# A change to a kernel

A Trainium2 kernel in raw Bass. Each change is traced through the code before it is run; then its result is given, and at the end why.

## The kernel

This version passes the check below. Parts that the changes do not touch are left out, as marked.

~~~python
from contextlib import ExitStack
import concourse.bass as bass
from concourse import mybir
def gps_layer(nc, x, src, dst, gnn_W, gnn_a, w_ql, w_qr, w_key, w_value, gate_W, gate_b, expert_W, expert_b, out):
    f32, f32r = mybir.dt.float32, mybir.dt.float32r
    f16, bf16 = mybir.dt.float16, mybir.dt.bfloat16
    i32, i16, u8 = mybir.dt.int32, mybir.dt.int16, mybir.dt.uint8
    ALU, ACT, AX = mybir.AluOpType, mybir.ActivationFunctionType, mybir.AxisListType
    P = 128
    N, D = x.shape
    E = src.shape[0]
    NE = expert_b.shape[0]
    NT = (N + P - 1) // P
    KB = D // P
    HALF = 512
    NH = D // HALF
    MB = HALF // P
# ... lines 18 to 22 left out
    NB = 7
    MERGE_Q = 9
    NTAB = 2
    CHC = 20
    NCH = EC // CHC
    TILE_CELLS = P * NT * P
    CELLS = NT * TILE_CELLS
# ... lines 30 to 36 stand in the diff
    NV = NE + 1
    NSLOT = NBLK + 2
    AT_ONCE = 3
    F32_MAX = 3.4028234e38
    QC = []
    for c in range(3):
        lo = 0 if not QC else QC[-1][0] + QC[-1][1]
        QC.append((lo, ((N - lo) // (3 - c) + 1) // 2 * 2))
# ... lines 45 to 49 left out
    with ctx:
# ... lines 51 to 63 left out
        def sem(name):
            return ctx.enter_context(nc.semaphore(name))
# ... lines 66 to 93 left out
        X = A + 6144
# ... lines 95 to 148 left out
        EX = BIG + 3 * KB * D
        gx = at("gx", EX, [P, D])
        lt_hi = at("lt_hi", EX + D, [P, KB, P], f32r)
        lt_lo = at("lt_lo", EX + 2 * D, [P, KB, P], f32r)
# ... lines 153 to 161 left out
        def gate(name, shape, dt=f32):
            nonlocal G
            words = 1
            for d in shape[1:]:
                words *= d
            if dt in (f16, bf16):
                words = (words + 1) // 2
            t = at(name, G, shape, dt)
            G += (words + 7) // 8 * 8
            assert G <= SMALL - HALF
            return t
# ... lines 173 to 196 left out
        tri2 = gate("tri2", [P, P])
# ... lines 198 to 203 left out
        YB = G
# ... lines 205 to 214 left out
        early_r = at("early_r", YB, [P, P, TE], f16)
        early_c = at("early_c", YB + P * TE // 2, [P, EARLY, TE], f16)
        early_t = gate("early_t", [P, NT, NE])
        early_s = gate("early_s", [P, NE])
        early_1 = gate("early_1", [P, NE])
        early_x = gate("early_x", [P, NE])
# ... lines 221 to 232 left out
        ident = small("ident", [P, P])
        ones = small("ones", [P, P])
# ... lines 235 to 267 left out
        early_of = small("early_of", [P, EARLY], i32)
# ... lines 269 to 274 left out
        ps = ctx.enter_context(nc.psum_tensor("ps", [P, 8, HALF], f32))
# ... lines 276 to 292 left out
        owner, first = [], {}
# ... lines 294 to 296 left out
        G_PIECES = []
        for m in range(KB):
            lo, width = m * P, D - m * P
# ... lines 300 to 304 left out
        G_TOGETHER = [(NB, NB + 1), (NB + 2, NB + 3), (NB + 4,)]
        def piece_of(row, col):
            return [i for i, (m, lo, w) in enumerate(G_PIECES) if m == col and lo <= row * P < lo + w][0]
# ... lines 308 to 323 left out
        def xt_jobs(parts):
            for part in parts:
                xt_of[part] = len(owner)
                owner.append("dve")
# ... lines 328 to 330 left out
        for t in range(NT):
            h_of[t] = len(owner)
            owner.append("act")
# ... lines 334 to 340 left out
        first["GNN"] = len(owner)
        gnn_job, tr_job = {}, {}
        def tr_jobs(t):
            tr_job[t] = len(owner)
# ... lines 345 to 361 stand in the diff
            return h_of[t] if h == 0 else first["H1"] + t
        def q_job(i, c):
# ... lines 364 to 371 left out
        s_full, s_free_act, s_free_dve = sem("s_full"), sem("s_free_act"), sem("s_free_dve")
# ... lines 373 to 400 left out
        s_xn2d = [sem(f"s_xn2d{i}") for i in range(2)]
# ... lines 402 to 406 left out
        s_bias = [sem(f"s_bias{b}") for b in range(NBIAS)]
        s_ehi, s_elo = sem("s_ehi"), sem("s_elo")
# ... lines 409 to 415 stand in the diff
        s_chain = sem("s_chain")
        s_pool = sem("s_pool")
        block = ctx.enter_context(nc.Block())
        ring_free = {2: first["T0"] + KB, 3: first["KV0"] + 4, 4: first["KV0"] + KB, 5: first["T1"] + KB,
                     6: first["KV1"] + 4, 7: first["KV1"] + KB}
# ... lines 421 to 428 stand in the diff
            if v == 1:
                return (s_elop, KB - FIRST_LO + k + 1) if k < FIRST_LO else (s_elo, k + 1)
# ... lines 431 to 437 left out
        def splits(stage, h, m):
            return SPLITS[stage, h].get(m, 0)
# ... lines 440 to 444 left out
        def _(sp):
# ... lines 446 to 485 left out
            sp.wait_ge(s_full, first["LOW"])
# ... lines 487 to 490 left out
            for h in range(NH):
                for m in range(KB):
                    for c in ROWS_AHEAD.get((h, m), []):
                        load_rows(c)
                    if h == 1 and m == 0:
                        sp.wait_ge(s_full, first["T1"] + KB)
# ... lines 497 to 502 left out
                    sp.wait_ge(s_free_dve, released(first[f"KV{h}"] + m)[1])
# ... lines 504 to 515 left out
            sp.wait_ge(s_full, XT_LAST + 1)
            for i in range(3):
                load_q(i)
            for h in range(NH):
                for t in range(NT):
                    n, w = NT * h + t, ROWS[t]
                    sp.wait_ge(*released(h_job(h, t)))
# ... lines 523 to 533 left out
            for i in range(NQ):
                for c, (lo, w) in enumerate(QC):
                    if i % 2 == 1:
                        sp.wait_ge(*released(q_job(i, c)))
                        sp.dma_start(q_d[i // 2 * P:(i // 2 + 1) * P, lo:lo + w], qs[:, c, 0:w]).then_inc(s_qs[c], 16)
                    if i == NQ - 1 and c == 0:
                        load_tile(0)
                    if i == NQ - 1 and c == 1:
                        sp.wait_ge(s_full, q_job(NQ - 2, 2) + 1)
                        load_tile(1)
                if i + 3 < NQ:
                    sp.wait_ge(s_full, q_job(i, 2) + 1)
                    load_q(i + 3)
                if i < 2 * UNITS:
                    h, r = divmod(i, UNITS)
                    sp.wait_ge(s_full, h_job(h, NT - 1) + 1)
# ... lines 550 to 555 left out
            sp.wait_ge(s_full, first["MIX"])
# ... lines 557 to 571 left out
            for t in range(NT):
# ... lines 573 to 577 left out
                for h in range(NH):
                    sp.wait_ge(*released(mix_job(t, h)))
# ... lines 580 to 583 left out
                if t + 3 < NT:
                    sp.wait_ge(s_full, mix_job(t, 1) + 1)
# ... lines 586 to 604 left out
            for t in range(NT + 1):
# ... lines 606 to 612 left out
                if t + 3 < NT:
                    load_target(t + 3)
# ... lines 615 to 624 stand in the diff
                    i = t - 1
                    sp.wait_ge(s_xn2, NT + i + 1)
                    sp.dma_start(xn2_d[i * P:i * P + ROWS[i], :], xn2[0:ROWS[i], i % 2, :]).then_inc(s_xn2d[i % 2], 16)
# ... lines 628 to 632 left out
            for i in range(2):
                sp.wait_ge(s_x2s[i], 16 * (NT // 2))
                sp.wait_ge(s_xn2d[i], 16 * (NT // 2))
            load_expert(2, range(LT2_ROW))
            sp.wait_ge(s_bounds, 1)
            first_block = [0, EARLY] + [sp.value_load(bounds[0:1, e:e + 1], min_val=EARLY + 1, max_val=NBLK) for e in range(1, NE + 1)]
# ... lines 639 to 641 left out
            sp.wait_ge(s_mm, EARLY * 3)
# ... lines 643 to 655 left out
        def _(pool):
            nc.gpsimd.memset(ident[:, :], 0.0).then_inc(s_pool, 1)
            nc.gpsimd.memset(ones[:, :], 1.0).then_inc(s_const, 1)
            pool.wait_ge(s_pool, 1)
            nc.gpsimd.affine_select(out=ident[:, :], in_=ident[:, :], compare_op=ALU.not_equal, fill=1.0,
# ... lines 661 to 667 left out
            pool.wait_ge(s_full, NB)
# ... lines 669 to 675 left out
            for j in range(EC):
                i, before = j % NTAB, j // NTAB
                if j % CHC == 0:
                    pool.wait_ge(s_pos, j // CHC + 1)
                if before > 0:
                    pool.wait_ge(s_scat[i], 16 * before)
# ... lines 682 to 685 left out
            for t in range(NT):
                pool.wait_ge(s_full, 1 + q_job(MERGE_Q + t // 2, t % 2))
                a, b = (cnt_d[i][t * TILE_CELLS:(t + 1) * TILE_CELLS, :].rearrange("(p c) o -> p (c o)", p=P) for i in range(NTAB))
                pool.dma_start(a, b, accum_op=ALU.add, max_dma_last_dim=4 * NT * P).then_inc(s_both, 16)
            def sum_tiles(t):
                pool.wait_ge(s_att, t + 1)
                if t >= 2:
                    pool.wait_ge(s_full, gnn_job[t - 2] + 3)
                if t == 0:
                    pool.wait_ge(s_full, first["GNN"])
# ... lines 696 to 705 left out
            def gather_early(i):
                nc.gpsimd.indirect_dma_start(out=gx[:, :], out_offset=None, in_=xn2_d[0:TE * P, :],
# ... lines 708 to 713 stand in the diff
                if t + 1 < NT:
                    sum_tiles(t + 1)
                if t == 1:
                    nc.gpsimd.iota(io_mid[:, :, :], [[1, P], [0, NT]], base=0, channel_multiplier=0,
                                   allow_small_or_imprecise_dtypes=True).then_inc(s_iom, 1)
                    nc.gpsimd.iota(io_slot[:, :, :], [[1, NSLOT], [0, 2 * NT]], base=0, channel_multiplier=0,
# ... lines 720 to 726 stand in the diff
                    nc.gpsimd.affine_select(out=tri2[:, :], in_=tri2[:, :], compare_op=ALU.is_ge, fill=1.0,
                                            base=0, pattern=[[-1, P]], channel_multiplier=1).then_inc(s_tri2, 1)
                    nc.gpsimd.iota(tok[:, :], [[P, NT]], base=0, channel_multiplier=1,
# ... lines 730 to 740 stand in the diff
                for k in rows:
                    pool.wait_ge(s_ehi, KB * v + k + 1)
                    nc.gpsimd.tensor_tensor(e_lo[v % NLO][k][:, :], e_raw[v % NLO][k][:, :], e_hi[v % 2][:, k, :].bitcast(f32),
                                            ALU.subtract).then_inc(s_elop, 1)
            chosen_lo(0, range(FIRST_LO, KB))
            for i in range(2):
                pool.wait_ge(s_xn2d[i], 16 * (NT // 2))
# ... lines 748 to 756 left out
            G.tensor_scalar(last_b[:, :], g_cum[:, :], EARLY - 1.0, None, ALU.add)
            step(G.tensor_tensor(pad_n[:, :], g_pos[:, 0, :], last_p[:, :], ALU.subtract))
            step(G.tensor_scalar(pad_n[:, :], pad_n[:, :], EARLY * P - MID, -1.0, ALU.is_ge, ALU.mult))
# ... lines 760 to 762 left out
            def gather_rows(index):
                nc.gpsimd.indirect_dma_start(out=gx[:, :], out_offset=None, in_=xn2_d,
                                             in_offset=bass.IndirectOffsetOnAxis(ap=index, axis=0)).then_inc(s_gx, 16)
            pool.wait_ge(s_tr, 2 * EARLY)
            gather_rows(tok_of[:, EARLY:EARLY + 1])
# ... lines 768 to 774 left out
            blocks = pool.value_load(bounds[0:1, NE:NE + 1], min_val=EARLY + NE, max_val=NBLK)
            chosen_lo(1, range(FIRST_LO))
            pool.wait_ge(s_tr, 2 * EARLY + 2)
            gather_rows(tok_of[:, EARLY + 1:EARLY + 2])
# ... lines 779 to 793 left out
            with pool.Fori(EARLY, blocks) as i:
                pool.wait_ge(s_tr, i * 2 + 4)
                nc.gpsimd.tensor_copy(tok_now[:, :], tok_of[:, bass.ds(i + 2, 1)]).then_inc(s_tok, 1)
                pool.wait_ge(s_tok, i - (EARLY - 1))
# ... lines 798 to 814 left out
        def _(act):
            def split_hi(u):
                c, r = divmod(u, UNITS)
                act.wait_ge(s_raw[u % 2], 16 * (u // 2 + 1))
                if c >= 2 and r == 0 and c in ring_free:
                    act.wait_ge(s_full, ring_free[c])
                nc.scalar.copy(w_hi[c % 2][:, 2 * r:2 * r + 2, :], w_raw[:, u % 2]).then_inc(s_whi, 1)
            def evac(n, dst_ap, rows=P, cols=HALF):
                act.wait_ge(s_full, n + 1)
# ... lines 824 to 831 left out
            for t in range(NT):
                act.wait_ge(s_var, t + 1)
                nc.scalar.activation(sdx[0:ROWS[t], t % 2:t % 2 + 1], mvx[0:ROWS[t], t % 2, 1:2], ACT.Sqrt).then_inc(s_sd, 1)
                for p, (lo, hi) in enumerate(XN_PARTS[t]):
                    act.wait_ge(s_xn, XN_COUNT[t] + p + 1)
                    nc.scalar.copy(xn_hi[0:ROWS[t], t, lo:hi], acc[0:ROWS[t], t, lo:hi]).then_inc(s_xhi, 1)
# ... lines 838 to 850 left out
            for h in range(NH):
                for m in range(KB):
                    if h == 1 and m == 0:
                        act.wait_ge(s_full, first["KV0"] + KB)
# ... lines 855 to 862 left out
            def xt_high(parts):
                for t, g in parts:
                    w = ROWS[t]
                    n = xt_of[(t, g)]
                    act.wait_ge(s_full, n + 1)
                    nc.scalar.copy(xt_hi[:, MB * g:MB * g + MB, t * P:t * P + w],
                                   ps[:, n % NB, :].rearrange("p (b c) -> p b c", c=P)[:, :, 0:w]).then_inc(s_hi, 1)
# ... lines 870 to 907 left out
            for t in range(NT):
# ... lines 909 to 915 left out
                if t == NT - 1:
                    act.wait_ge(s_full, mix_job(NT - 3, 1) + 1)
# ... lines 918 to 920 left out
            def nodes_out(i):
# ... lines 922 to 925 left out
                for h in range(NH):
                    n = gnn_half(i, h)
                    act.wait_ge(s_full, n + 1)
                    c = slice(h * HALF, (h + 1) * HALF)
                    nc.scalar.activation(hneg[0:w, c], ps[0:w, n % NB, :], ACT.Exp, scale=rsum[0:w, i:i + 1])
                    nc.scalar.activation(hp[0:w, i % 2, c], ps[0:w, n % NB, :], ACT.Copy, bias=1.0,
                                         scale=rsum[0:w, i:i + 1]).then_inc(s_free_act, 1)
            def gate_in(i):
# ... lines 934 to 936 left out
                for g in range(2):
                    n = tr_job[i] + g
                    act.wait_ge(s_full, n + 1)
                    nc.scalar.copy(xg[:, i % 2, MB * g:MB * g + MB, 0:w],
                                   ps[:, n % NB, :].rearrange("p (b c) -> p b c", c=P)[:, :, 0:w]).then_inc(s_free_act, 1)
            for t in range(NT + 1):
                if 1 <= t < NT:
                    act.wait_ge(s_att, t + 1)
                    if t >= 2:
                        act.wait_ge(s_full, gnn_job[t - 2] + 3)
# ... lines 947 to 954 left out
                    gate_in(t - 4)
            def expert_hi(e, rows):
# ... lines 957 to 966 stand in the diff
            expert_hi(0, range(0, 1))
            gate_in(NT - 2)
# ... lines 969 to 975 stand in the diff
            act.wait_ge(s_gate_used, NT)
            for g in range(2):
                block_hi(1, g, lt2_hi)
            for i in range(2):
                act.wait_ge(s_x2s[i], 16 * (NT // 2))
                act.wait_ge(s_xn2d[i], 16 * (NT // 2))
# ... lines 982 to 987 left out
            first_block = [0, EARLY] + [act.value_load(bounds[0:1, e:e + 1], min_val=EARLY + 1, max_val=NBLK) for e in range(1, NE + 1)]
            act.wait_ge(s_mm, 3)
            for g in range(2):
                block_hi(EARLY, g)
# ... lines 992 to 998 left out
            for i in range(EARLY):
                left_weighed(i)
            for v in range(1, NV):
# ... lines 1002 to 1004 left out
                with act.Fori(first_block[v], first_block[v + 1]) as i:
                    if v == NV - 1:
                        left_weighed(i)
                    for h in range(NH):
                        act.wait_ge(s_mm, i * 3 + (2 + h))
                        block_hi(i + 1, h)
# ... lines 1011 to 1015 left out
        def _(dve):
            chained = [0]
            def link(i):
                chained[0] += 1
                i.then_inc(s_chain, 1)
                dve.wait_ge(s_chain, chained[0])
# ... lines 1022 to 1027 left out
            def evac_lo(n, dst_ap, src_ap, hi_ap):
                hi_count[0] += 1
                dve.wait_ge(s_hi, hi_count[0])
                nc.vector.tensor_tensor(dst_ap, src_ap, hi_ap.bitcast(f32), ALU.subtract).then_inc(s_free_dve, 1)
# ... lines 1032 to 1073 left out
            def gram_lo(i):
                m, lo, w = G_PIECES[i]
# ... lines 1076 to 1087 left out
            for i, keys in enumerate(LOW_BANKS):
                n, w = first["LOW"] + 2 * i + 1, len(keys) * P
                dve.wait_ge(s_full, n + 1)
                nc.vector.tensor_copy(gl_lo[:, LOWER[keys[0]]:LOWER[keys[0]] + w], ps[:, n % NB, 0:w]).then_inc(s_free_dve, 1)
# ... lines 1092 to 1111 left out
            for h in range(NH):
# ... lines 1113 to 1123 left out
                for m in range(KB):
# ... lines 1125 to 1134 left out
                    dve.wait_ge(s_full, n + 1)
# ... lines 1136 to 1138 left out
                    nc.vector.tensor_copy(kv_out[:, m % 4], ps[:, n % NB, :]).then_inc(s_free_dve, 1)
# ... lines 1140 to 1160 left out
            for h in range(NH):
                for t in range(NT):
                    w, n = ROWS[t], NT * h + t
                    c = slice(h * HALF, (h + 1) * HALF)
                    dve.wait_ge(*released(h_job(h, t)))
# ... lines 1166 to 1181 left out
            def q_product(j):
                i, c = divmod(j, 3)
                if i % 2 == 1:
                    n, w = q_job(i, c), QC[c][1]
                    dve.wait_ge(s_full, n + 1)
                    dve.wait_ge(s_free_act, released(q_job(i - 1, c))[1])
                    V.tensor_tensor(qs[:, c, 0:w], ps[:, n % NB, 0:w], qs[:, c, 0:w], ALU.mult).then_inc(s_free_dve, 1)
# ... lines 1189 to 1202 left out
            def scores(t):
                z = att[t % 2][:, :, :]
                dve.wait_ge(s_alb[t % 2], 16 * (t // 2 + 1))
                if t == 1:
                    dve.wait_ge(s_full, first["GNN"])
# ... lines 1208 to 1228 left out
            def mix_add(j):
# ... lines 1230 to 1232 left out
                dve.wait_ge(s_full, n + 1)
                nc.vector.tensor_tensor(xm[0:w, j % 2, :], ps[0:w, n % NB, :], xm[0:w, j % 2, :], ALU.add).then_inc(s_free_dve, 1)
# ... lines 1235 to 1272 left out
            eb = slice(0, TE)
            def early_choice():
                dve.wait_ge(s_tri2, 5)
                V.memset(sc[:, TE:NT, :], 0.0)
                V.memset(g_ends[:, :], 0.0)
                V.memset(bounds[:, 0:1], EARLY)
                V.memset(rest[:, :, :], 1.0)
                V.memset(spot[:, :, :], 0.0)
                link(V.tensor_scalar(valid[:, :], tok[:, :], float(N), None, ALU.is_lt))
                link(V.scalar_tensor_tensor(tokv[:, :], tok[:, :], 1.0, valid[:, :], ALU.add, ALU.mult))
                V.tensor_copy(tokv16[:, :], tokv[:, :])
                dve.wait_ge(s_gate_used, TE)
                link(V.tensor_tensor(sc[:, eb, :], gps[:, eb, :], over_tiles(gb[:, :], TE), ALU.add))
# ... lines 1286 to 1293 stand in the diff
                link(V.tensor_reduce(early_m[:, :], early_1[:, :], AX.X, ALU.max))
                V.tensor_scalar(early_e[:, :], early_m[:, :], -1.0, float(NE), ALU.mult, ALU.add).then_inc(s_early, 1)
# ... lines 1296 to 1302 stand in the diff
                link(V.scalar_tensor_tensor(early_i[:, :], early_q[:, :], EARLY * P - MID, early_n[:, :], ALU.is_lt, ALU.mult))
                link(V.tensor_scalar(early_h[:, :], early_q[:, :], P - MID, None, ALU.is_ge))
                link(V.scalar_tensor_tensor(early_l[:, :], early_h[:, :], -float(P), early_q[:, :], ALU.mult, ALU.add))
                link(V.tensor_tensor(early_r[:, :, :], io_mid[:, :, eb], early_l[:, :].unsqueeze(1).to_broadcast([P, P, TE]), ALU.is_equal))
                link(V.tensor_tensor(early_k[:, :], early_i[:, :], tokv[:, eb], ALU.mult))
# ... lines 1308 to 1315 stand in the diff
                for c in range(2):
                    link(V.tensor_tensor(g_prod[:, c, eb, :], g_pick[:, c, eb, :], early_t[:, eb, :], ALU.mult))
                link(V.tensor_reduce(spot[:, :, eb], g_prod[:, :, eb, :], AX.X, ALU.add))
                link(V.tensor_scalar(rest[:, :, eb], spot[:, :, eb], -1.0, 1.0, ALU.mult, ALU.add))
                link(V.tensor_tensor(spot[:, :, eb], spot[:, :, eb], early_q[:, :].unsqueeze(1).to_broadcast([P, 2, TE]), ALU.mult))
            for t in range(NT + 2):
                if 1 <= t < NT:
                    att_split(t)
                if 2 <= t < NT + 2:
# ... lines 1325 to 1327 left out
                    dve.wait_ge(s_full, n + 1)
                    rs = rsum[0:w, i:i + 1]
# ... lines 1330 to 1339 stand in the diff
                    pieces = [(NH - 1, slice(0, D))] if i < NT - 1 else [(h, slice(h * HALF, (h + 1) * HALF)) for h in range(NH)]
                    x2v = x_in[0:w, i % 2, :]
                    for h, c in pieces:
                        hv = hp[0:w, i % 2, c]
                        dve.wait_ge(s_free_act, released(gnn_half(i, h))[1])
                        link(nc.vector.scalar_tensor_tensor(hv, hneg[0:w, c], 1.0, hv, ALU.min, ALU.max))
                        dve.wait_ge(s_mx[i % 2], 16 * (i // 2 + 1))
                        last = nc.vector.scalar_tensor_tensor(x2v[:, c], hv, -1.0, x2v[:, c], ALU.add, ALU.add)
# ... lines 1348 to 1354 stand in the diff
                    weights(t + 1)
                if 2 <= t < NT + 2:
# ... lines 1357 to 1367 left out
                    if i >= 2:
                        dve.wait_ge(s_full, tr_job[i - 2] + 2)
# ... lines 1370 to 1388 stand in the diff
            S = sc[:, :, :]
            w = ROWS[-1]
            V.tensor_tensor(sc[:, TE:NT - 1, :], gps[:, TE:NT - 1, :], over_tiles(gb[:, :], NT - 1 - TE), ALU.add)
            link(V.tensor_tensor(sc[0:w, NT - 1, :], gps[0:w, NT - 1, :], gb[0:w, :], ALU.add))
            choose(slice(TE, NT))
# ... lines 1394 to 1400 left out
            link(V.scalar_tensor_tensor(g_run[:, :, :], g_run[:, :, :], EARLY * P - 1.0 - MID, over_ends(g_ends[:, 0:NE]),
# ... lines 1402 to 1407 left out
            V.tensor_scalar(bounds[:, 1:NE + 1], g_cum[:, :], float(EARLY), None, ALU.add).then_inc(s_bounds, 1)
# ... lines 1409 to 1411 left out
            for g in range(2):
                block_lo(1, g, lt2_hi, lt2_lo)
# ... lines 1414 to 1512 left out
        def _(pe):
            def bank_free(n):
                if n >= NB:
                    pe.wait_ge(*released(n - NB))
# ... lines 1517 to 1522 left out
            def gram_piece(i, t):
                m, lo, w = G_PIECES[i]
# ... lines 1525 to 1528 left out
                if t == NT - 1:
                    last.then_inc(s_full, 1)
            for t in range(NT):
                for i in range(NB):
                    m, lo, w = G_PIECES[i]
# ... lines 1534 to 1550 left out
            for i, keys in enumerate(LOW_BANKS):
                for part, (g, n) in enumerate(((gu_hi, first["LOW"] + 2 * i), (gu_lo, first["LOW"] + 2 * i + 1))):
                    bank_free(n)
                    pe.wait_ge(s_free_dve, released(first["G"] + max(piece_of(row, col) for row, col in keys))[1])
# ... lines 1555 to 1559 left out
                    last.then_inc(s_full, 1)
# ... lines 1561 to 1566 left out
            for h in range(NH):
                c = 3 * h
                chunk_ready(c)
                if h == 0:
                    pe.wait_ge(*released(first["LOW"] - 1))
                for j, m in enumerate(T_ORDER):
                    n = first[f"T{h}"] + j
                    if h == 0 and j == 1:
                        for x in (1, 2):
                            pe.wait_ge(*released(first["T0"] - x))
# ... lines 1577 to 1579 left out
                    last.then_inc(s_full, 1)
                for m in range(KB):
# ... lines 1582 to 1587 left out
                    for j, k in enumerate(T_ORDER):
                        if m == 0:
                            pe.wait_ge(*released(first[f"T{h}"] + j))
                        last = three(ps[:, n % NB, :], w_hi[c % 2][:, k, col:col + P], w_lo[c % 2][:, k, col:col + P],
                                     t_hi[:, k, :], t_lo[:, k, :], j, KB - 1)
                    last.then_inc(s_full, 1)
            def transposes(n, tile, g, w):
# ... lines 1595 to 1597 left out
                last.then_inc(s_full, 1)
# ... lines 1599 to 1604 left out
            def nodes_times(h, t):
                c, n, w = C_W + h, h_job(h, t), ROWS[t]
                bank_free(n)
                if h == 0:
                    pe.wait_ge(*released(xt_of[(t, 1)]))
# ... lines 1610 to 1614 left out
                last.then_inc(s_full, 1)
# ... lines 1616 to 1621 left out
            for i, c in Q_SEQ:
                lo, w = QC[c]
# ... lines 1624 to 1626 left out
                for k in range(KB):
                    last = three(ps[:, n % NB, 0:w], q_hi[i % 3][:, k, :], q_lo[i % 3][:, k, :],
                                 xt_hi[:, k, lo:lo + w], xt_lo[:, k, lo:lo + w], k, KB - 1)
                last.then_inc(s_full, 1)
            pe.wait_ge(s_kvlo, 2 * UNITS)
            for t in range(NT):
                w, i = ROWS[t], NQ + t
                pe.wait_ge(s_qlo, i + 1)
                for h in range(NH):
                    n = mix_job(t, h)
                    bank_free(n)
                    for k in range(KB):
                        last = three(ps[0:w, n % NB, :], q_hi[i % 3][:, k, 0:w], q_lo[i % 3][:, k, 0:w],
                                     w_hi[h][:, k, :], w_lo[h][:, k, :], k, KB - 1)
                    last.then_inc(s_full, 1)
            def gate(i):
                w = ROWS[i]
                if i == 0:
                    pe.wait_ge(s_gw, 32)
                pe.wait_ge(*released(tr_job[i] + 1))
                for k in range(KB):
                    last = nc.tensor.matmul(ps[0:w, 7, i * NE:(i + 1) * NE], xg[:, i % 2, k, 0:w], gw[:, k, :],
                                            start=(k == 0), stop=(k == KB - 1))
                last.then_inc(s_gate_used, 1)
            def rows_transposed(i):
                pe.wait_ge(s_xn2, NT + i + 1)
                for g in range(2):
                    n = tr_job[i] + g
                    bank_free(n)
                    transposes(n, xn2[:, i % 2, :], g, ROWS[i])
            def nodes_half(t, h):
                w, n = ROWS[t], gnn_half(t, h)
                bank_free(n)
                for d in range(NT):
                    r = ROWS[d]
                    last = three(ps[0:w, n % NB, :], att_hi[t % 2][0:r, d, 0:w], att_lo[t % 2][0:r, d, 0:w],
                                 h_hi[0:r, d, h * HALF:(h + 1) * HALF], h_lo[0:r, d, h * HALF:(h + 1) * HALF], d, NT - 1)
                last.then_inc(s_full, 1)
            def weight_sums(t):
                w, n = ROWS[t], gnn_sum(t)
# ... lines 1667 to 1674 stand in the diff
                    pe.wait_ge(s_hlo, NT)
# ... lines 1676 to 1690 stand in the diff
                c = slice(h * HALF, (h + 1) * HALF)
                for k in rows:
                    if k % MB == 0:
                        pe.wait_ge(s_llo, i * 2 + (k // MB + 1))
                    pe.wait_ge(s_ehi, k + 1)
                    pe.wait_ge(*lows_done(0, k))
                    last = three(ps[:, EARLY_BANKS[i][h], :], hi[:, k, :], lo[:, k, :], e_hi[0][:, k, c], e_lo[0][k][:, c], k, KB - 1)
                    if k == KB - 1 or (h == 1 and k == KB - 2):
# ... lines 1699 to 1723 stand in the diff
            nc.tensor.matmul(ps[:, 7, 0:NE], tri2[:, :], g_tot[:, :], start=True, stop=True)
            nc.tensor.matmul(ps[:, 7, NE:2 * NE], ones[:, :], g_tot[:, :], start=True, stop=True).then_inc(s_gtotp, 1)
            pe.wait_ge(s_gx, 32)
            pe.wait_ge(s_llo, 2)
            for g in range(2):
                block_transposes(g)
            early_part(0, 1, range(MB // 2, MB))
            for h in range(NH):
                early_part(1, h, range(MB))
# ... lines 1733 to 1738 left out
            early_part(0, 0, range(MB, KB))
            pe.wait_ge(s_route, 1)
            pe.wait_ge(s_non, 1)
            nc.tensor.matmul(ps[:, 6, 0:NE], tri2[:, :], pad_n[:, :], start=True, stop=True).then_inc(s_nonp, 1)
            early_part(0, 1, range(MB, KB))
            pe.wait_ge(s_gx, 48)
            pe.wait_ge(s_llo, 4)
            for g in range(2):
                block_transposes(g)
            early_part(1, 0, range(MB, KB))
# ... lines 1749 to 1759 left out
            early_part(1, 1, range(MB, KB))
            pe.wait_ge(s_bounds, 1)
            first_block = [0, EARLY] + [pe.value_load(bounds[0:1, e:e + 1], min_val=EARLY + 1, max_val=NBLK) for e in range(1, NE + 1)]
            for v in range(1, NV):
                with pe.Fori(first_block[v], first_block[v + 1]) as i:
                    for h in range(NH):
                        c = slice(h * HALF, (h + 1) * HALF)
                        pe.wait_ge(s_ye, i * 2 + (1 + h))
                        for k in range(KB):
                            if h == 0 and k % MB == 0:
                                pe.wait_ge(s_llo, i * 2 + (k // MB + 1))
# ... lines 1771 to 1783 left out
def kernel(**inputs):
# ... lines 1785 to 1789 left out
    for name in _INS:
        a = np.ascontiguousarray(inputs[name])
        arrays["in_" + name] = a
        args.append(nc.dram_tensor("in_" + name, a.shape, mybir.dt.from_np(a.dtype), kind="ExternalInput").ap())
# ... lines 1794 to 1797 left out
~~~

## The check

Each version is built for the chip and then run in the instruction-level simulator with its race detector on. The run must end, and the outputs must be finite and agree with the reference within bounds. A version can fail by a data race, a semaphore race, a deadlock, NaN or inf, wrong values, a read of memory that it has not written, or a refusal by the build. The simulator fills memory that was never written with NaN and refuses most reads of bytes that still belong to an earlier tile.

## Change 1, to the kernel above

~~~diff
--- before.py
+++ after.py
@@ -30,7 +30,7 @@
     LATER = 1024.0
     assert EC % CHC == 0 and CHC % NTAB == 0 and EP < LATER and CELLS + P < 2 ** 24
     NEG_SLOPE, GNN_EPS, LN_EPS, GATE_EPS, W_THRES, TOPK = 0.1, 1e-5, 1e-5, 1e-4, 0.1, 2
-    TE, EARLY = 6, 2
+    TE, EARLY = 5, 2
     FULL = TE * P * TOPK // NE
     assert FULL * NE == TE * P * TOPK and P <= FULL <= EARLY * P and TE < NT and ROWS[TE - 1] == P
     NBLK = EARLY + (TOPK * N - FULL + NE * P) // P
@@ -345,17 +345,23 @@
             owner.extend(["act"] * 2)
         for t in range(NT):
             if t == NT - 1:
+                early_rows_job = len(owner)
+                owner.append("dve")
                 tr_jobs(NT - 3)
             gnn_job[t] = len(owner)
-            owner.extend(["act", "dve", "act"] if t == NT - 1 else ["act", "act", "dve"])
+            if t == NT - 2:
+                early_tot_job = len(owner) + 1
+                owner.extend(["act", "dve", "act", "dve"])
+            else:
+                owner.extend(["act", "dve", "act"] if t == NT - 1 else ["act", "act", "dve"])
             if 2 <= t < NT - 1:
                 tr_jobs(t - 2)
         for t in range(NT - 2, NT):
             tr_jobs(t)
         def gnn_half(t, h):
-            return gnn_job[t] + (2 * h if t == NT - 1 else h)
+            return gnn_job[t] + (2 * h if t >= NT - 2 else h)
         def gnn_sum(t):
-            return gnn_job[t] + (1 if t == NT - 1 else 2)
+            return gnn_job[t] + {NT - 1: 1, NT - 2: 3}.get(t, 2)
         def released(n):
             return (s_free_act if owner[n] == "act" else s_free_dve), owner[:n + 1].count(owner[n])
         def h_job(h, t):
@@ -409,7 +415,7 @@
         s_gx, s_tok, s_tr, s_lhi, s_llo, s_mm, s_ye = (sem(n) for n in (
             "s_gx", "s_tok", "s_tr", "s_lhi", "s_llo", "s_mm", "s_ye"))
         s_passed = sem("s_passed")
-        s_early, s_earlyp, s_elop = sem("s_early"), sem("s_earlyp"), sem("s_elop")
+        s_early, s_elop = sem("s_early"), sem("s_elop")
         s_put, s_y, s_sc = sem("s_put"), [sem(f"s_y{h}") for h in range(2)], [sem(f"s_sc{h}") for h in range(2)]
         s_gpos, s_non, s_nonp, s_pre, s_padt, s_pad, s_padp, s_rows, s_step = (sem(n) for n in (
             "s_gpos", "s_non", "s_nonp", "s_pre", "s_padt", "s_pad", "s_padp", "s_rows", "s_step"))
@@ -421,8 +427,9 @@
         GNN_END = gnn_job[NT - 1] + 3
         FIRST_LO = 4
         AHEAD = [0] + [5] * (NE - 1)
-        TOTALS, CHOSEN, PLACED, ROUTED = 1, 2, 3, 4
+        TOTALS, CHOSEN, PLACED = 1, 2, 3
         EARLY_BANKS = [(0, 1), (3, 2)]
+        EARLY_TR = 2
         def lows_done(v, k):
             if v == 0:
                 return (s_elo, k + 1) if k < FIRST_LO else (s_elop, k - FIRST_LO + 1)
@@ -615,10 +622,11 @@
                 for i in ([2, 3] if t == 0 else [t + 3]):
                     if i < NT:
                         load_counts(i)
-                if t == NT:
+                if t == NT - 1:
                     sp.wait_ge(s_early, CHOSEN)
                     chosen = sp.value_load(early_e[0:1, 0:1], min_val=0, max_val=NE - 1)
                     load_chosen(chosen, range(MB))
+                if t == NT:
                     sp.wait_ge(s_full, GNN_END)
                     load_chosen(chosen, range(MB, KB))
                 if t >= 1:
@@ -708,6 +716,11 @@
                                              in_offset=bass.IndirectOffsetOnAxis(ap=early_of[:, i:i + 1], axis=0)).then_inc(s_gx, 16)
             sum_tiles(0)
             for t in range(NT + 2):
+                if t == NT:
+                    for i in range(2):
+                        pool.wait_ge(s_xn2d[i], 16 * len(range(i, TE, 2)))
+                    pool.wait_ge(*released(early_rows_job))
+                    gather_early(0)
                 if t >= 2:
                     pool.wait_ge(s_var, NT + t - 1)
                     nc.gpsimd.tensor_tensor(nt2[:, :], mv[:, 1:2], hexp[:, :], ALU.pow).then_inc(s_sd, 1)
@@ -720,7 +733,7 @@
                                    allow_small_or_imprecise_dtypes=True).then_inc(s_tri2, 1)
                     pool.wait_ge(s_iom, 1)
                     nc.gpsimd.tensor_scalar(io_mid[:, :, :], io_mid[:, :, :], -MID, None, ALU.add).then_inc(s_tri2, 1)
-                if t == NT - 1:
+                if t == NT - 2:
                     pool.wait_ge(s_att, NT)
                     nc.gpsimd.memset(tri2[:, :], 0.0).then_inc(s_pool, 1)
                     pool.wait_ge(s_pool, 4)
@@ -730,11 +743,6 @@
                                    allow_small_or_imprecise_dtypes=True).then_inc(s_tri2, 1)
                     nc.gpsimd.iota(io16[:, :], [[1, P]], base=0, channel_multiplier=0,
                                    allow_small_or_imprecise_dtypes=True).then_inc(s_tri2, 1)
-                if t == NT:
-                    for i in range(2):
-                        pool.wait_ge(s_xn2d[i], 16 * (TE // 2))
-                    pool.wait_ge(s_early, ROUTED)
-                    gather_early(0)
             pool.wait_ge(s_tr, 2)
             gather_early(1)
             def chosen_lo(v, rows):
@@ -957,10 +965,10 @@
                 for k in rows:
                     act.wait_ge(s_er[e % NLO][k // 2], 32 * (e // NLO + 1))
                     nc.scalar.copy(e_hi[e % 2][:, k, :], e_raw[e % NLO][k][:, :]).then_inc(s_ehi, 1)
-            def block_hi(i, g, into=None):
+            def block_hi(i, g, into=None, bank=4):
                 act.wait_ge(s_tr, i * 2 + (g + 1))
                 nc.scalar.copy((into or lt_hi)[:, MB * g:MB * g + MB, :],
-                               ps[:, 4 + g, :].rearrange("p (b c) -> p b c", c=P)).then_inc(s_lhi, 1)
+                               ps[:, bank + g, :].rearrange("p (b c) -> p b c", c=P)).then_inc(s_lhi, 1)
             gate_in(NT - 3)
             nodes_out(NT - 1)
             act.wait_ge(s_full, GNN_END)
@@ -969,7 +977,7 @@
             expert_hi(0, range(1, FIRST_LO))
             gate_in(NT - 1)
             for g in range(2):
-                block_hi(0, g)
+                block_hi(0, g, bank=EARLY_TR)
             expert_hi(0, range(FIRST_LO, KB))
             act.wait_ge(s_gate, 1)
             nc.scalar.activation(g_p[:, :, :], g_p[:, :, :], ACT.Exp).then_inc(s_gexp, 1)
@@ -1286,8 +1294,9 @@
                 choose(eb)
                 V.tensor_reduce(early_s[:, :], g_mask[:, eb, :].rearrange("p t e -> p e t"), AX.X, ALU.add).then_inc(s_early, 1)
             def early_places():
-                before, total = ps[:, 7, P:P + NE], ps[:, 7, P + NE:P + 2 * NE]
-                dve.wait_ge(s_earlyp, 1)
+                n = early_tot_job
+                before, total = ps[:, n % NB, 0:NE], ps[:, n % NB, NE:2 * NE]
+                dve.wait_ge(s_full, n + 1)
                 link(V.tensor_reduce(early_m[:, :], total, AX.X, ALU.max))
                 link(V.tensor_scalar(early_1[:, :], total, early_m[:, 0:1], None, ALU.is_ge))
                 link(V.tensor_tensor(early_1[:, :], early_1[:, :], rank[:, :], ALU.mult))
@@ -1296,7 +1305,8 @@
                 link(V.tensor_scalar(early_1[:, :], early_1[:, :], early_m[:, 0:1], None, ALU.is_equal))
                 link(V.tensor_tensor(early_t[:, eb, :], g_mask[:, eb, :], over_tiles(early_1[:, :], TE), ALU.mult))
                 link(V.tensor_reduce(early_n[:, :], early_t[:, eb, :], AX.X, ALU.add))
-                link(V.tensor_tensor(early_x[:, :], before, early_1[:, :], ALU.mult))
+                V.tensor_tensor(early_x[:, :], before, early_1[:, :], ALU.mult).then_inc(s_free_dve, 1)
+                dve.wait_ge(s_free_dve, released(n)[1])
                 link(V.tensor_reduce(early_b[:, :], early_x[:, :], AX.X, ALU.add))
                 link(V.tensor_tensor_scan(early_q[:, :], early_n[:, :], early_n[:, :], 0.0, ALU.add, ALU.max))
                 link(V.tensor_scalar(early_q[:, :], early_q[:, :], early_b[:, 0:1], -1.0 - MID, ALU.add, ALU.add))
@@ -1308,8 +1318,9 @@
                 link(V.tensor_tensor(early_c[:, 1, :], early_k[:, :], early_h[:, :], ALU.mult))
                 V.tensor_tensor(early_c[:, 0, :], early_k[:, :], early_c[:, 1, :], ALU.subtract).then_inc(s_early, 1)
             def early_tokens():
-                dve.wait_ge(s_earlyp, 2)
-                V.tensor_scalar(early_of[:, :], ps[:, 7, P + 2 * NE:P + 2 * NE + EARLY], -1.0, 0.0, ALU.add, ALU.max).then_inc(s_early, 1)
+                n = early_rows_job
+                dve.wait_ge(s_full, n + 1)
+                V.tensor_scalar(early_of[:, :], ps[:, n % NB, 0:EARLY], -1.0, 0.0, ALU.add, ALU.max).then_inc(s_free_dve, 1)
             def early_taken():
                 link(V.tensor_tensor(early_t[:, eb, :], early_t[:, eb, :], over_experts(early_i[:, :]), ALU.mult))
                 link(V.tensor_tensor(g_mask[:, eb, :], g_mask[:, eb, :], early_t[:, eb, :], ALU.subtract))
@@ -1330,10 +1341,10 @@
                     nc.vector.tensor_scalar(rs, ps[0:w, n % NB, 0:1], GNN_EPS, None, ALU.add).then_inc(s_free_dve, 1)
                     dve.wait_ge(s_free_dve, released(n)[1])
                     nc.vector.reciprocal(rs, rs).then_inc(s_rsum, 1)
+                if t == NT - 1:
+                    early_choice()
                 if t == NT:
-                    early_choice()
-                if t == NT + 1:
-                    early_places()
+                    early_tokens()
                 if t + 1 < NT:
                     scores(t + 1)
                 if 2 <= t < NT + 2:
@@ -1348,7 +1359,6 @@
                         if h == 0:
                             link(last)
                             nc.vector.bn_stats(stats[0:w, 0, :], x2v[:, c])
-                            early_tokens()
                         else:
                             last.then_inc(s_x2, 1)
                 if t + 1 < NT:
@@ -1370,19 +1380,22 @@
                         dve.wait_ge(s_xn2d[i % 2], 16 * (i // 2))
                     nc.vector.tensor_scalar(xn2[0:w, i % 2, :], x2v, mv[0:w, 0:1], nt1[0:w, :],
                                             ALU.subtract, ALU.mult).then_inc(s_xn2, 1)
-            early_taken()
+                if t == NT - 1:
+                    early_places()
+                if t == NT:
+                    early_taken()
             def expert_lo(v, rows):
                 for k in rows:
                     dve.wait_ge(s_ehi, KB * v + k + 1)
                     V.tensor_tensor(e_lo[v % NLO][k][:, :], e_raw[v % NLO][k][:, :], e_hi[v % 2][:, k, :].bitcast(f32),
                                     ALU.subtract).then_inc(s_elo, 1)
-            def block_lo(i, g, hi=lt_hi, lo=lt_lo):
+            def block_lo(i, g, hi=lt_hi, lo=lt_lo, bank=4):
                 dve.wait_ge(s_lhi, i * 2 + (g + 1))
-                V.tensor_tensor(lo[:, MB * g:MB * g + MB, :], ps[:, 4 + g, :].rearrange("p (b c) -> p b c", c=P),
+                V.tensor_tensor(lo[:, MB * g:MB * g + MB, :], ps[:, bank + g, :].rearrange("p (b c) -> p b c", c=P),
                                 hi[:, MB * g:MB * g + MB, :].bitcast(f32), ALU.subtract).then_inc(s_llo, 1)
             expert_lo(0, range(FIRST_LO))
             for g in range(2):
-                block_lo(0, g)
+                block_lo(0, g, bank=EARLY_TR)
             dve.wait_ge(s_gate_used, NT)
             def over_ends(v):
                 return v.unsqueeze(2).to_broadcast([P, NE, NT])
@@ -1667,8 +1680,23 @@
                 bank_free(n)
                 pe.wait_ge(s_sum, t + 1)
                 nc.tensor.matmul(ps[0:w, n % NB, 0:2], att_sum[:, t % 2, 0:w], ones[:, 0:2], start=True, stop=True).then_inc(s_full, 1)
+            def early_totals():
+                n = early_tot_job
+                bank_free(n)
+                pe.wait_ge(s_early, TOTALS)
+                nc.tensor.matmul(ps[:, n % NB, 0:NE], tri2[:, :], early_s[:, :], start=True, stop=True)
+                nc.tensor.matmul(ps[:, n % NB, NE:2 * NE], ones[:, :], early_s[:, :], start=True, stop=True).then_inc(s_full, 1)
+            def early_rows():
+                n = early_rows_job
+                bank_free(n)
+                pe.wait_ge(s_early, PLACED)
+                for t in range(TE):
+                    last = nc.tensor.matmul(ps[:, n % NB, 0:EARLY], early_r[:, :, t], early_c[:, :, t],
+                                            start=(t == 0), stop=(t == TE - 1))
+                last.then_inc(s_full, 1)
             for t in range(NT):
                 if t == NT - 1:
+                    early_rows()
                     rows_transposed(NT - 3)
                 pe.wait_ge(s_attlo, t + 1)
                 if t == 0:
@@ -1676,15 +1704,17 @@
                 if t < NT - 1:
                     for h in range(NH):
                         nodes_half(t, h)
+                        if t == NT - 2 and h == 0:
+                            early_totals()
                     weight_sums(t)
                     if t >= 3:
                         gate(t - 3)
                     if t >= 2:
                         rows_transposed(t - 2)
-            def block_transposes(g):
+            def block_transposes(g, bank=4):
                 for b in range(MB):
                     k = MB * g + b
-                    last = nc.tensor.transpose(ps[:, 4 + g, b * P:(b + 1) * P], gx[:, k * P:(k + 1) * P], ident[:, :])
+                    last = nc.tensor.transpose(ps[:, bank + g, b * P:(b + 1) * P], gx[:, k * P:(k + 1) * P], ident[:, :])
                 last.then_inc(s_tr, 1)
             def early_part(i, h, rows):
                 hi, lo = (lt_hi, lt_lo) if i == 0 else (lt2_hi, lt2_lo)
@@ -1699,25 +1729,16 @@
                         last.then_inc(s_mm, 1)
             nodes_half(NT - 1, 0)
             weight_sums(NT - 1)
-            pe.wait_ge(s_early, TOTALS)
-            nc.tensor.matmul(ps[:, 7, P:P + NE], tri2[:, :], early_s[:, :], start=True, stop=True)
-            nc.tensor.matmul(ps[:, 7, P + NE:P + 2 * NE], ones[:, :], early_s[:, :], start=True, stop=True).then_inc(s_earlyp, 1)
             nodes_half(NT - 1, 1)
-            pe.wait_ge(s_early, PLACED)
-            for t in range(TE):
-                last = nc.tensor.matmul(ps[:, 7, P + 2 * NE:P + 2 * NE + EARLY], early_r[:, :, t], early_c[:, :, t],
-                                        start=(t == 0), stop=(t == TE - 1))
-            last.then_inc(s_earlyp, 1)
             rows_transposed(NT - 2)
-            pe.wait_ge(s_early, ROUTED)
             gate(NT - 4)
             gate(NT - 3)
             gate(NT - 2)
             rows_transposed(NT - 1)
-            gate(NT - 1)
             pe.wait_ge(s_gx, 16)
             for g in range(2):
-                block_transposes(g)
+                block_transposes(g, bank=EARLY_TR)
+            gate(NT - 1)
             early_part(0, 0, range(MB))
             early_part(0, 1, range(MB // 2))
             pe.wait_ge(s_gtot, 1)
~~~

### Trace

1. Hunks in order.
- `TE` 6→5: changes `FULL`, the shapes of `early_r`/`early_c`, the slice `eb`, and the gather's source rows.
- `owner`: one "dve" job inside tile NT-2 (totals), one before `tr_jobs(NT-3)` (rows). `gnn_half` and `gnn_sum` are remapped.
- `s_earlyp` and `ROUTED` are removed; `EARLY_TR = 2` is added.
- SP: first half of `load_chosen` moves to t == NT-1.
- Pool: `gather_early(0)` moves to the head of t == NT with a new wait; the tri2/tok/io16 setup moves to NT-2.
- ACT, DVE, PE: block 0 transposes use banks 2 and 3.
- DVE: choice and places at t = NT-1, tokens and taken at t = NT. The operands leave bank 7 for ring banks.
- PE: `early_totals` sits between the halves of tile NT-2, `early_rows` before `rows_transposed(NT-3)`, and block 0 transposes before `gate(NT-1)`.

2. What is NT? In the passing version DVE waits `s_gate_used, TE` = 6 before TOTALS. PE reaches its TOTALS wait after loop gates t = 3..NT-2, which is NT-4 gates. Six are needed, so NT ≥ 10. At NT = 12 a further gate would write bank 7 beside DVE's read of `gps`, and the three `QC` widths (≤512) bound NT at 12. NT is even by `16 * (NT // 2)`. NT = 10 is used below.

3. Constants. A `FULL` between 128 and 256 at TE=6 fits NE=8 (192). TE=5 gives 1280//8 = 160, exact and at least P, so the assert holds. `NBLK` has 32 more in its numerator; it may gain one block or none. N is not printed; the early buffers shrink.

4. Do the gates suffice for `early_choice`? PE calls `gate(t-3)` at t = 3..7, giving gates 0..4, so `s_gate_used` = 5 before tile 8. The wait is for 5. Gate(4) needs ACT's `gate_in(4)` at ACT t=8, whose printed waits involve only tile 6 work. It is met.

5. Job numbers, with a = `gnn_job[8]`. a h0 act, a+1 totals dve, a+2 h1 act, a+3 sum dve, a+4..5 tr6, a+6 rows dve, a+7..8 tr7, a+9 h0 act, a+10 sum dve, a+11 h1 act, a+12..13 tr8, a+14..15 tr9. PE issues half(8,0), totals, half(8,1), sum, gate(5), tr6, rows, tr7, half(9,0), sum, half(9,1), tr8, tr9: equal. `gnn_half(8,1)` = a+2, `gnn_sum(8)` = a+3, and `GNN_END` = a+12 still covers a+11. The printed waits `gnn_job[t-2] + 3` reach at most tile 7, which keeps three jobs.

6. DVE release order: sum 7 (t=9), totals via `early_x` (end of t=9), sum 8 (t=10), rows via `early_tokens`, sum 9 (t=11). This matches the owners. `early_x` is the last reader of the totals bank, and earlier readers are linked. ACT's order is unchanged: h8, tr6, tr7, h9, tr8, tr9.

7. Is there a cycle at totals? PE a+1 waits for TOTALS. DVE t=9 before that needs `att_split(9)` (ACT t=9, which waits `gnn_job[7]+3` = a-2) and sum 7 at a-3; both precede a. It also needs `s_tri2` 5: Pool t=8 does `sum_tiles(9)` after `s_att` 10, which DVE reaches at t=8. No cycle.

8. At rows? DVE must pass tile 7's normalisation, which waits `tr_job[5]+2` = a, already full, and `s_sd` from Pool t=9. It then waits for totals at a+2. PE's jobs between need releases a-5..a-2 (ACT nodes 7, sum 7, tr5), none needing rows. Then tr7 at a+7 waits for h0(8): ACT needs rsum 8, which DVE writes at t=10 before `early_tokens`. a+8 waits for totals, released at t=9. It closes.

9. Pool t=10 now blocks before its pow. DVE's normalisation of tile 8 needs that pow, but `early_tokens` precedes it in DVE, and rows precedes on PE. SP at t=9 blocks on CHOSEN before storing xn2 of tile 8; CHOSEN comes from DVE t=9, before that tile. It runs.

10. Gather counts: `len(range(0,5,2))` = 3 gives 48, `len(range(1,5,2))` = 2 gives 32. Can tile 5's increments fill the 32? DVE waits `s_xn2d[1]` ≥ 32 before writing xn2 of tile 5, so that store starts after tile 3's has landed. The same holds for 48 and tile 6. `released(early_rows_job)` orders the write of `early_of` before Pool reads it.

11. Bank 7. The Trainium skill's PSUM page makes a TensorE write beside a VectorE read of one bank and quadrant an error. DVE reads `gps[:, eb]` after gate 4. The next writer is gate(5), after `early_totals` has waited for TOTALS, whose increment follows the read. `early_places` and `early_tokens` no longer read bank 7, so losing ROUTED exposes nothing. The final `sc` add waits `s_gate_used, NT`. Safe.

12. Banks 2 and 3, now written before `gate(9)`. Is tr9 there, still being read by ACT? Counting: G 12 pieces; LOW 28 blocks by four, 14 jobs; xt 20; T and KV 32; H 20; Q 48; MIX 20: 166. Tiles 0..7 add 36, so a = 202, bank 6. LOW and xt sizes are inferred, as their lines are left out. tr9 sits in banks 6 and 0. Banks 2 and 3 last held a+10 and a+11. The sum was read before xn2 of tile 9, on which `rows_transposed(9)` waits; h1(9) was released before tr8, on which `gate(8)` waits. The same count puts the old tr9 at 4 and 5, the old block banks, then guarded by `gate(9)`. `early_part(0,0)` in bank 0 comes after `gate(9)`.

13. Readers: `block_hi(0, g, bank=EARLY_TR)` and `block_lo` agree. `early_part(1, ...)` overwrites 3 and 2 after `pe.wait_ge(s_llo, 2)`, after both reads. Block 1 uses 4 and 5 on all three engines.

14. Two starting matmuls share the totals bank in disjoint columns. Each group is a single matmul, so cleared bits lose nothing.

15. SBUF lifetimes. tri2 is written once `s_att` reaches 10, perhaps before `att_split(9)`; `gx`, `early_r` and the first expert rows are also written earlier. Old `gx` could already land beside half(9,1), so it does not cover `h_hi` or `att_hi[1]`; `early_rows` completing implies half(8,·) is done. The overlaying addresses are left out, so aliasing with `att` or `att_sum` cannot be tested.

16. `early_taken` at t=10 follows linked `early_q`, `early_i` and `early_t`, and touches nothing tiles 8 and 9 use by name. Later routing reads it after the loop.

17. Weighing: the job order, counts, bank 7 and waits close. The riskiest new access is the block 0 transposes into banks 2 and 3 ahead of `gate(NT-1)`, closed by `gate(NT-2)`'s release wait and `pe.wait_ge(s_xn2, NT + i + 1)`. What remains is an unseen SBUF overlay, which would be a race. The forecast is a pass.

Verdict before the run: it passes the check (chance of passing: 74 in 100).

### Result

The version passed the check. It also gave the right result on a Trainium2 chip.

## Why change 1 passed

A near version failed with a data race:

~~~text
PsumBankConflict: PSUM bank conflict (core 0): DVE READ(ps) and the earlier PE WRITE(ps) both use PSUM bank 7, partitions 0-31, and nothing orders them: the earlier instruction is PE instruction #4021 and engine DVE is only synchronized with PE instructions through #3986.
Prior Instruction I-10180 :  PE Matmult out=[dt.float32@ps_set+3624:[[4096, 128], [1, 8]]] in=[dt.float32@gw_117_set+24:[[64, 128], [1, 8]], dt.float32@xg_116_set+1408:[[2048, 128], [1, 128]]] start_tensor_calc=False stop_tensor_calc=False tile_size=(128, 128) tile_position=(0, 0) 
[cut]
~~~

From that version to this one (the hunks that bear on the fault; 4 others are left out):

~~~diff
--- before.py
+++ after.py
@@ -346,7 +346,13 @@
         for t in range(NT):
             if t == NT - 1:
+                early_rows_job = len(owner)
+                owner.append("dve")
                 tr_jobs(NT - 3)
             gnn_job[t] = len(owner)
-            owner.extend(["act", "dve", "act"] if t == NT - 1 else ["act", "act", "dve"])
+            if t == NT - 2:
+                early_tot_job = len(owner) + 1
+                owner.extend(["act", "dve", "act", "dve"])
+            else:
+                owner.extend(["act", "dve", "act"] if t == NT - 1 else ["act", "act", "dve"])
             if 2 <= t < NT - 1:
                 tr_jobs(t - 2)
@@ -354,7 +360,7 @@
             tr_jobs(t)
         def gnn_half(t, h):
-            return gnn_job[t] + (2 * h if t == NT - 1 else h)
+            return gnn_job[t] + (2 * h if t >= NT - 2 else h)
         def gnn_sum(t):
-            return gnn_job[t] + (1 if t == NT - 1 else 2)
+            return gnn_job[t] + {NT - 1: 1, NT - 2: 3}.get(t, 2)
         def released(n):
             return (s_free_act if owner[n] == "act" else s_free_dve), owner[:n + 1].count(owner[n])
@@ -1289,6 +1295,7 @@
                 V.tensor_reduce(early_s[:, :], g_mask[:, eb, :].rearrange("p t e -> p e t"), AX.X, ALU.add).then_inc(s_early, 1)
             def early_places():
-                before, total = ps[:, 7, P:P + NE], ps[:, 7, P + NE:P + 2 * NE]
-                dve.wait_ge(s_earlyp, 1)
+                n = early_tot_job
+                before, total = ps[:, n % NB, 0:NE], ps[:, n % NB, NE:2 * NE]
+                dve.wait_ge(s_full, n + 1)
                 link(V.tensor_reduce(early_m[:, :], total, AX.X, ALU.max))
                 link(V.tensor_scalar(early_1[:, :], total, early_m[:, 0:1], None, ALU.is_ge))
@@ -1299,5 +1306,6 @@
                 link(V.tensor_tensor(early_t[:, eb, :], g_mask[:, eb, :], over_tiles(early_1[:, :], TE), ALU.mult))
                 link(V.tensor_reduce(early_n[:, :], early_t[:, eb, :], AX.X, ALU.add))
-                link(V.tensor_tensor(early_x[:, :], before, early_1[:, :], ALU.mult))
+                V.tensor_tensor(early_x[:, :], before, early_1[:, :], ALU.mult).then_inc(s_free_dve, 1)
+                dve.wait_ge(s_free_dve, released(n)[1])
                 link(V.tensor_reduce(early_b[:, :], early_x[:, :], AX.X, ALU.add))
                 link(V.tensor_tensor_scan(early_q[:, :], early_n[:, :], early_n[:, :], 0.0, ALU.add, ALU.max))
@@ -1673,13 +1682,17 @@
                 nc.tensor.matmul(ps[0:w, n % NB, 0:2], att_sum[:, t % 2, 0:w], ones[:, 0:2], start=True, stop=True).then_inc(s_full, 1)
             def early_totals():
+                n = early_tot_job
+                bank_free(n)
                 pe.wait_ge(s_early, TOTALS)
-                nc.tensor.matmul(ps[:, 7, P:P + NE], tri2[:, :], early_s[:, :], start=True, stop=True)
-                nc.tensor.matmul(ps[:, 7, P + NE:P + 2 * NE], ones[:, :], early_s[:, :], start=True, stop=True).then_inc(s_earlyp, 1)
+                nc.tensor.matmul(ps[:, n % NB, 0:NE], tri2[:, :], early_s[:, :], start=True, stop=True)
+                nc.tensor.matmul(ps[:, n % NB, NE:2 * NE], ones[:, :], early_s[:, :], start=True, stop=True).then_inc(s_full, 1)
             def early_rows():
+                n = early_rows_job
+                bank_free(n)
                 pe.wait_ge(s_early, PLACED)
                 for t in range(TE):
-                    last = nc.tensor.matmul(ps[:, 7, P + 2 * NE:P + 2 * NE + EARLY], early_r[:, :, t], early_c[:, :, t],
+                    last = nc.tensor.matmul(ps[:, n % NB, 0:EARLY], early_r[:, :, t], early_c[:, :, t],
                                             start=(t == 0), stop=(t == TE - 1))
-                last.then_inc(s_earlyp, 1)
+                last.then_inc(s_full, 1)
             for t in range(NT):
                 if t == NT - 1:
@@ -1719,5 +1732,4 @@
             nodes_half(NT - 1, 1)
             rows_transposed(NT - 2)
-            pe.wait_ge(s_early, ROUTED)
             gate(NT - 4)
             gate(NT - 3)
~~~

The move brings the early totals in front of `gate(5)`, which PE issues at t = 8 and which writes bank 7. The easiest break is DVE's read of the totals while that gate runs.

The near version kept them in `ps[:, 7, P:P + NE]`. Its message names a PE write at `ps_set+3624`: 3584 + 40, so bank 7, gate column 40 = 5·8. The `xg` offset 1408 = 1024 + 3·128 gives k = 3. DVE was ordered only through #3986, likely the totals matmul that raised `s_earlyp`. Thirty matmuls of `nodes_half(8, 1)` (three per `d`, assumed), one weight sum and four gate matmuls make 35, exactly #4021. The DVE read is then likely the first use of `total` in `early_places`. The columns differ, but the PSUM page makes bank × quadrant the unit, and the message applies it.

Here the totals have a ring job, `ps[:, n % NB, 0:NE]`, never bank 7. `early_x` releases it, and `bank_free` holds the bank's next writer. The `gps` read in `early_choice` is covered by `pe.wait_ge(s_early, TOTALS)` ahead of `gate(5)`. In the starting kernel the totals followed all the loop's gates, and `pe.wait_ge(s_early, ROUTED)` stood before `gate(NT - 4)`.

The trace in hindsight. The forecast was right. Step 11 decided it: `early_totals` waits for TOTALS before `gate(5)`, and `early_places` has left bank 7; steps 5 to 8 close the ring order. Step 4 is wrong that ACT's printed waits at t = 8 involve only tile 6 work: `act.wait_ge(s_att, t + 1)` also waits for tile 8's attention, which is harmless because DVE runs `weights(8)` at t = 7, before `early_choice`. Step 15 is false in "old `gx` could already land beside half(9,1)": the old gather waited for ROUTED, which needed `s_earlyp` 2, raised by matmuls issued after `nodes_half(NT - 1, 1)`, and matmuls complete in order. So that argument did not clear `h_hi` or `att_hi`; the clean run settles the overlay doubt for the simulator's race detector. Step 15 left the addresses open, and step 12 inferred the LOW and xt job counts from lines left out. The message agrees with NE = 8 and `gate(5)`.

To carry over. When work whose result another engine reads from a shared PSUM bank moves earlier in PE's program, list every later PE write to that bank and quadrant, whatever its columns, and find the wait that holds it behind the other engine's last read, or move the operand to a bank with its own release.
